# A change to a kernel

A Trainium2 kernel in raw Bass. Each change is traced through the code before it is run; then its result is given, and at the end why.

## The inputs

From the reference program:

~~~python
kernel_name = 'mk_vit_tower_postln_d1_tok_img256_r4_887709'
~~~

The reference program's inputs, by name, type and shape:

~~~text
x: float32 [4, 64, 128, 64]
L0_tok_W: float32 [64, 1152]
L0_attn_Wq: float32 [64, 64]
L0_attn_bq: float32 [64]
L0_attn_Wk: float32 [64, 64]
L0_attn_bk: float32 [64]
L0_attn_Wv: float32 [64, 64]
L0_attn_bv: float32 [64]
L0_ffn_Wq_pk: float32 [64, 512]
L0_ffn_pk_keys: float32 [2, 64, 8, 32]
L0_ffn_Wq: float32 [64, 512]
L0_ffn_keys_table: float32 [32768, 64]
L0_ffn_values_table: float32 [32768, 64]
L0_ffn_Wo: float32 [512, 64]
~~~

## The kernel

This version passes the check below. Parts that the changes do not touch are left out, as marked.

~~~python
from contextlib import ExitStack
import concourse.bass as bass
from concourse import mybir
F32, F16, BF16, U32 = mybir.dt.float32, mybir.dt.float16, mybir.dt.bfloat16, mybir.dt.uint32
ALU = mybir.AluOpType
ACT = mybir.ActivationFunctionType
AX_X = mybir.AxisListType.X
B, C, T, V = 4, 64, 128, 64
PATCH, STRIDE = 16, 8
N = T // STRIDE
S = V * N
P = 128
TPB = S // P
TILES = B * TPB
VT = P // N
D = 64
FREQS = PATCH // 2 + 1
H, NK, TOPK, DK = 8, 64, 16, 32
NKV = NK * NK
KV = 2 * D
SCALE = D ** -0.5
EPS = 1e-5
NEWTON = 3
NORM_STEPS = 4 + 3 * NEWTON
FRONT_STEPS = 3 + NORM_STEPS
ROUTE_STEPS = 17
NEG = -1e30
LOW = -3e38
SLOTS = 3
DENSE = 2
GH = H - DENSE
CHUNKS = NKV // P
PAIRS = CHUNKS // 2
PAIRS_AT = {3: (0, 4), 4: (4, 10), 5: (10, PAIRS)}
DENSE_STEPS = 11
GROUP = 4
LANES = 4
BLOCKS = [(0, 1, 16), (1, 1, 8), (2, 2, 5), (4, 4, 3), (8, 8, 1)]
CAND = sum(nr * nc_ for _, nr, nc_ in BLOCKS)
PLACES = -(-CAND // 8) * 8
MID = NKV // 2
def build(nc, x, w_tok, w_qkv, w_pk, keys, w_q, table, w_o, dft, ident_d, mask_d, iota_d, rank_d, select_d, hbase_d, out):
    with ExitStack() as ctx:
        def sb(name, shape, dt=F32):
            return ctx.enter_context(nc.sbuf_tensor(name, shape, dt))
        def ps(name, shape):
            return ctx.enter_context(nc.psum_tensor(name, shape, F32))
        def sem(name):
            return ctx.enter_context(nc.semaphore(name))
        ident = sb("ident", [P, P])
        identb = sb("identb", [P, P], BF16)
        mask = sb("mask", [P, S - P + S], BF16)
# ... lines 53 to 63 left out
        v1 = sb("v1", [P, TPB, D])
        kT = sb("kT", [D, H, S])
        vs = sb("vs", [P, TPB, H, D])
        xin = sb("xin", [P, T * VT])
        hT = sb("hT", [D + 1, P])
# ... lines 69 to 97 left out
        G = sb("G", [P, SLOTS, TOPK, KV])
        dense = sb("dense", [P, DENSE, CHUNKS, KV])
        wtok = dense[0:4 * FREQS].rearrange("p g c d -> p (g c) d")
        inv_sum = sb("inv_sum", [P, DENSE])
        zerob = sb("zerob", [P, DENSE * KV], BF16)
        dense_sum = sb("dense_sum", [P, DENSE * KV])
        stack = sb("stack", [P, DENSE, 2 * NK])
        picks = sb("picks", [P, DENSE, 2 * NK])
# ... lines 106 to 113 left out
        kvn = [sb(f"kvn_{i}", [P, KV]) for i in range(2)]
        qT = sb("qT", [D, H, P])
# ... lines 116 to 119 left out
        on = sb("on", [P, H * D])
        oT = sb("oT", [P, 4, P])
        col2 = [sb(f"col2_{i}", [P, 4]) for i in range(2)]
# ... lines 123 to 125 left out
        psS = ps("psS", [P, S])
        psT = ps("psT", [P, S])
        psA = ps("psA", [P, S])
        psO = ps("psO", [P, 512])
        psF = ps("psF", [D, P])
# ... lines 131 to 157 left out
        kv_summed = sem("kv_summed")
        v_ready = sem("v_ready")
        kT_done = sem("kT_done")
        kT_ready = sem("kT_ready")
        qT_done = sem("qT_done")
        qT_ready = sem("qT_ready")
        s2_done = sem("s2_done")
        max2_ready = sem("max2_ready")
        p2_ready = sem("p2_ready")
        p2T_done = sem("p2T_done")
        p2T_ready = sem("p2T_ready")
        pv2_done = sem("pv2_done")
        o_ready = sem("o_ready")
# ... lines 171 to 180 left out
        mix_step = sem("mix_step")
        scores_step = sem("scores_step")
# ... lines 183 to 192 left out
        pair_summed = sem("pair_summed")
        sums_taken = sem("sums_taken")
# ... lines 195 to 204 left out
        block = ctx.enter_context(nc.Block())
        def tile_in_batch(t):
            return t % TPB
        def own(engine):
            engine.sem_inc(own_waits, 1)
        @block.sync
        def _(sp):
            def load_x(t):
                src = x[bass.ds(t, 1)].rearrange("o c s v -> (o c) s v")
                view = xin[:].rearrange("p (s v) -> p s v", v=VT)
                sp.dma_start(view[0:C], src).then_inc(x_loaded, 16)
                sp.dma_start(view[C:P, 0:T - STRIDE], src[:, STRIDE:T]).then_inc(x_loaded, 16)
                sp.dma_start(view[C:P, T - STRIDE:T],
                             src[:, T - 1:T].broadcast_to([C, STRIDE, VT])).then_inc(x_loaded, 16)
# ... lines 219 to 231 left out
            def store(t):
                sp.wait_ge(y_ready, t + 1)
                own(sp)
                sp.dma_start(out[bass.ds(t, 1)].rearrange("o p d -> (o p) d"), yo[:]).then_inc(stored, 16)
                sp.wait_ge(stored, 16 * t + 16)
                sp.sem_inc(yo_free, 1)
# ... lines 238 to 245 left out
        def _(pool):
            nc.gpsimd.memset(vs[:], 0.0)
            nc.gpsimd.memset(kT[:], 0.0).then_inc(zeroed, 1)
            def gathers(t, first):
                for h in range(GH):
                    if h % GROUP == 0:
                        pool.wait_ge(routed, 2 * t + h // GROUP + 1)
                    if not (first and h < SLOTS):
                        pool.wait_ge(rows_used, GH * t + h - SLOTS + 1)
                    own(pool)
                    for k in range(TOPK):
                        pool.indirect_dma_start(
                            G[:, h % SLOTS, k, :], None, table,
                            bass.IndirectOffsetOnAxis(idx[:, h, k:k + 1], 0),
                        ).then_inc(gathered[h % SLOTS], 16)
# ... lines 261 to 264 left out
        def _(pe):
            def scores_T(probs, done):
                for j in range(TPB):
                    last = pe.transpose(psT[:, j * P:(j + 1) * P], probs[:, j * P:(j + 1) * P], ident[:])
                last.then_inc(done, 1)
            def masked_scores(t, dst, q, k, done):
                for i in range(2):
                    cols = dst[:, i * 512:(i + 1) * 512]
                    at = (TPB - 1) * P + i * 512 - tile_in_batch(t) * P
                    pe.matmul(cols, q, k[:, i * 512:(i + 1) * 512], start=True, stop=False)
                    last = pe.matmul(cols, identb[:], mask[:, bass.ds(at, 512)], start=False, stop=True)
                last.then_inc(done, 1)
            pe.wait_ge(c_loaded, 16 * (2 + len(consts)))
            for o in range(D):
                pe.matmul(psS[:, o * STRIDE:(o + 1) * STRIDE], wtok[:, o, :], dftm[:], start=True, stop=True)
# ... lines 280 to 282 left out
            pe.wait_ge(prep_act, 1)
            def front_tokens(t):
                pe.wait_ge(x_loaded, 48 * t + 48)
                xv = xin[:].rearrange("p (n s v) -> p s v n", s=STRIDE, v=VT)
                for s in range(STRIDE):
                    last = pe.matmul(psA[0:D, 0:P], weff[:, s, :], xv[:, s], start=(s == 0), stop=(s == STRIDE - 1))
                last.then_inc(tok_done, 1)
                pe.wait_ge(hT_ready, t + 1)
                pe.matmul(psA[0:D, 128:256], wqkv[:, 0, :], hT[:], start=True, stop=True)
                pe.matmul(psA[0:D, 256:384], wqkv[:, 1, :], hT[:], start=True, stop=True)
                pe.matmul(psA[:, 384:448], hT[:], wqkv[:, 2, :], start=True, stop=True)
                pe.transpose(psA[:, 448:512], hT[0:D, :], ident[0:D, 0:D]).then_inc(proj_done, 1)
            def front_attention(t):
                pe.wait_ge(qkv_ready, t + 1)
                masked_scores(t, psA, q1T[:], k1T[:], s1_done)
                pe.wait_ge(p1_ready, t + 1)
                scores_T(prob1, p1T_done)
                pe.wait_ge(p1T_ready, t + 1)
                for j in range(TPB):
                    last = pe.matmul(psA[:, 0:D], pT1[:, j * P:(j + 1) * P], v1[:, j, :],
                                     start=(j == 0), stop=(j == TPB - 1))
                last.then_inc(pv1_done, 1)
            def front_scores(t):
                pe.wait_ge(x1_ready, t + 1)
                own(pe)
                pe.transpose(psA[0:D, 128:256], x1[:], ident[:]).then_inc(x1T_done, 1)
                pe.wait_ge(x1T_ready, t + 1)
                for j in range(2):
                    last = pe.matmul(psA[:, j * 512:(j + 1) * 512], x1T[:], msim[:, j * 512:(j + 1) * 512],
                                     start=True, stop=True)
                last.then_inc(sims_done, 1)
                pe.wait_ge(sims_ready, t + 1)
            def queries(t):
                for h in range(H):
                    last = pe.matmul(psT[0:D, h * P:(h + 1) * P], wffq[:, h * D:(h + 1) * D], x1T[:],
                                     start=True, stop=True)
                last.then_inc(qT_done, 1)
                pe.wait_ge(qT_ready, t + 1)
            def dense_turn(t):
                pe.wait_ge(picks_ready, t + 1)
                for g in range(DENSE):
                    pe.transpose(psT[:, g * P:(g + 1) * P], stack[:, g, :], ident[:])
                    last = pe.transpose(psT[:, (DENSE + g) * P:(DENSE + g + 1) * P], picks[:, g, :], ident[:])
                last.then_inc(picksT_done, 1)
                pe.wait_ge(picksT_ready, t + 1)
            def dense_pairs(t, h, first_tile):
                first, end = PAIRS_AT[h]
                half = DENSE * P
                def score(q):
                    n = PAIRS * t + q
                    if not (first_tile and q == 0):
                        pe.wait_ge(exp_ready, n)
                        pe.wait_ge(wT_ready, n)
                    for c in range(2):
                        rows = select[:, 2 * q + c, :]
                        for i in range(3):
                            pe.matmul(psA[:, c * half:(c + 1) * half], rows, parts[i][:], start=(i == 0), stop=(i == 2))
                        last = pe.matmul(psA[:, (2 + c) * half:(3 + c) * half], rows, picksT[:], start=True, stop=True)
                    last.then_inc(pair_scored, 1)
                if first == 0:
                    pe.wait_ge(parts_ready, t + 1)
                    if first_tile:
                        pe.wait_ge(dense_loaded, 16 * DENSE)
                pe.wait_ge(o_ready, H * t + h - 1)
                score(first)
                pe.matmul(psO[:, 256:512], identb[:], zerob[:], start=True, stop=False)
                for q in range(first, end):
                    if q + 1 < end:
                        score(q + 1)
                    pe.wait_ge(wT_ready, PAIRS * t + q + 1)
                    for c in range(2):
                        for g in range(DENSE):
                            at = (DENSE * c + g) * P
                            last = pe.matmul(psO[:, 256 + g * KV:256 + (g + 1) * KV], wT[:, q % 2, at:at + P],
                                             dense[:, g, 2 * q + c, :],
                                             start=False, stop=False)
                    if q == end - 1:
                        last = pe.matmul(psO[:, 256:512], identb[:], zerob[:], start=False, stop=True)
                    last.then_inc(pair_summed, 1)
            def slot(new, old, first_tile=False):
                if old:
                    t, h = old
                    pe.wait_ge(p2_ready, H * t + h + 1)
                    scores_T(prob, p2T_done)
                    pe.wait_ge(p2T_ready, H * t + h + 1)
                    if not (first_tile and h == 0):
                        pe.wait_ge(o_ready, H * t + h)
                    if h in PAIRS_AT:
                        pe.wait_ge(sums_taken, len(PAIRS_AT) * t + list(PAIRS_AT).index(h) + 1)
                    for j in range(TPB):
                        last = pe.matmul(psO[:, h % 2 * D:(h % 2 + 1) * D], pT[:, j * P:(j + 1) * P], vs[:, j, h, :],
                                         start=(j == 0), stop=(j == TPB - 1))
                    last.then_inc(pv2_done, 1)
                if new:
                    t, h = new
                    pe.wait_ge(kv_summed, H * t + h + 1)
                    own(pe)
                    pe.transpose(psF[:], kvn[h % 2][:, 0:D], ident[:]).then_inc(kT_done, 1)
                    pe.wait_ge(kT_ready, H * t + h + 1)
                    pe.wait_ge(v_ready, H * t + h + 1)
                    masked_scores(t, psS, qT[:, h, :], kT[:, h, :], s2_done)
            def back(t):
                pe.wait_ge(o_ready, H * t + H)
                for c in range(4):
                    last = pe.transpose(psT[:, c * P:(c + 1) * P], on[:, c * P:(c + 1) * P], ident[:])
                last.then_inc(oT_done, 1)
                pe.wait_ge(oT_ready, t + 1)
                for c in range(4):
                    last = pe.matmul(psO[:, 2 * D:3 * D], oT[:, c, :], wo[:, c, :], start=(c == 0), stop=(c == 3))
                last.then_inc(wo_done, 1)
            def tile(t, first_tile=False, last_tile=False):
                for h in range(H):
                    slot((t, h), (t, h - 1) if h else None if first_tile else (t - 1, H - 1), first_tile)
                    if h == 1 and not first_tile:
                        back(t - 1)
                    if h == 3:
                        dense_turn(t)
                    if not last_tile:
                        if h == 1:
                            front_tokens(t + 1)
                        if h == 2:
                            front_attention(t + 1)
                        if h == 3:
                            front_scores(t + 1)
                        if h == 7:
                            queries(t + 1)
                    if h in PAIRS_AT:
                        dense_pairs(t, h, first_tile)
            front_tokens(0)
            front_attention(0)
            front_scores(0)
            queries(0)
            tile(0, first_tile=True)
            with pe.Fori(1, TILES - 1) as t:
                tile(t)
            tile(TILES - 1, last_tile=True)
            slot(None, (TILES - 1, H - 1))
            back(TILES - 1)
        @block.scalar
        def _(act):
            act.wait_ge(prep_pe, 1)
            nc.scalar.copy(weff[:].rearrange("p s o -> p o s"), psS[:, 0:512].rearrange("p (o s) -> p o s", s=STRIDE))
            nc.scalar.copy(msim[:], psT[0:D, :])
            act.wait_ge(zeroed, 4)
            nc.scalar.copy(mask[:, 0:S], prob1[:])
            nc.scalar.copy(mask[:, S:], pT1[:, 0:S - P])
            nc.scalar.copy(select[:].rearrange("p c m -> p (c m)"), onehots[:].rearrange("p g c k -> p (g c k)"))
            nc.scalar.copy(identb[:], ident[:]).then_inc(prep_act, 1)
            def front_tokens(t):
                j = tile_in_batch(t)
                act.wait_ge(tok_done, t + 1)
                nc.scalar.copy(hT[0:D, :], psA[0:D, 0:P]).then_inc(hT_ready, 1)
                act.wait_ge(proj_done, t + 1)
                nc.scalar.mul(q1T[:], psA[0:D, 128:256], SCALE)
                nc.scalar.copy(k1T[:, bass.ds(j * P, P)], psA[0:D, 256:384])
                nc.scalar.copy(v1[:, bass.ds(j, 1), :].rearrange("p o d -> p (o d)"), psA[:, 384:448])
                nc.scalar.copy(hn[:], psA[:, 448:512]).then_inc(qkv_ready, 1)
            def front_attention(t):
                act.wait_ge(max1_ready, t + 1)
                nc.scalar.activation(prob1[:], psA[:], ACT.Exp, bias=col[:, 1:2], accum_out=col[:, 2:3]).then_inc(p1_ready, 1)
                act.wait_ge(p1T_done, t + 1)
                nc.scalar.copy(pT1[:], psT[:]).then_inc(p1T_ready, 1)
            def front_scores(t):
                act.wait_ge(x1T_done, t + 1)
                nc.scalar.copy(x1T[:], psA[0:D, 128:256]).then_inc(x1T_ready, 1)
                act.wait_ge(sims_done, t + 1)
                nc.scalar.copy(sims[:].rearrange("p a h k -> p (a h k)"), psA[:]).then_inc(sims_ready, 1)
            def route_keys(t, r):
                act.wait_ge(cc_ready, 2 * t + r + 1)
                nc.scalar.copy(ccm[:, :, 0:CAND, :], cc[:, :, :, None].broadcast_to([P, GROUP, CAND, TOPK])).then_inc(ccm_ready, 1)
            def route_pairs(t, r):
                act.wait_ge(fd_ready, 2 * t + r + 1)
                nc.scalar.activation(fe[:], fd[:], ACT.Exp).then_inc(fe_ready, 1)
            def queries(t):
                act.wait_ge(qT_done, t + 1)
                nc.scalar.mul(qT[:].rearrange("p h q -> p (h q)"), psT[0:D, :], SCALE).then_inc(qT_ready, 1)
            def slot(new, old):
                if old:
                    t, h = old
                    c = col2[h % 2]
                    act.wait_ge(max2_ready, H * t + h + 1)
                    nc.scalar.activation(prob[:], psS[:], ACT.Exp, bias=c[:, 1:2], accum_out=c[:, 2:3]).then_inc(p2_ready, 1)
                    act.wait_ge(p2T_done, H * t + h + 1)
                    nc.scalar.copy(pT[:], psT[:]).then_inc(p2T_ready, 1)
                if new:
                    t, h = new
                    act.wait_ge(kv_summed, H * t + h + 1)
                    nc.scalar.copy(vs[:, bass.ds(tile_in_batch(t), 1), h, :].rearrange("p o d -> p (o d)"),
                                   kvn[h % 2][:, D:KV]).then_inc(v_ready, 1)
                    act.wait_ge(kT_done, H * t + h + 1)
                    nc.scalar.copy(kT[:, h, bass.ds(tile_in_batch(t) * P, P)], psF[:]).then_inc(kT_ready, 1)
            def dense_turn(t):
                act.wait_ge(picksT_done, t + 1)
                nc.scalar.copy(stackT[:], psT[:, 0:DENSE * P])
                nc.scalar.copy(parts[0][:], psT[:, 0:DENSE * P])
                nc.scalar.copy(picksT[:], psT[:, DENSE * P:2 * DENSE * P]).then_inc(picksT_ready, 1)
            def dense_pairs(t, h):
                for q in range(*PAIRS_AT[h]):
                    act.wait_ge(pair_scored, PAIRS * t + q + 1)
                    nc.scalar.activation(expT[:, q % 2, :], psA[:, 0:2 * DENSE * P], ACT.Exp).then_inc(exp_ready, 1)
            def back(t):
                act.wait_ge(oT_done, t + 1)
                nc.scalar.copy(oT[:].rearrange("p c q -> p (c q)"), psT[:, 0:512]).then_inc(oT_ready, 1)
            def tile(t, first_tile=False, last_tile=False):
                for h in range(H):
                    slot((t, h), (t, h - 1) if h else None if first_tile else (t - 1, H - 1))
                    if h == 0:
                        route_pairs(t, 1)
                    if h == 1 and not first_tile:
                        back(t - 1)
                    if h == 3:
                        dense_turn(t)
                    if not last_tile:
                        if h == 1:
                            front_tokens(t + 1)
                        if h == 2:
                            front_attention(t + 1)
                        if h == 3:
                            front_scores(t + 1)
                    if h in PAIRS_AT:
                        dense_pairs(t, h)
                    if not last_tile:
                        if h == 4 or h == 7:
                            route_keys(t + 1, 0 if h == 4 else 1)
                        if h == 5:
                            route_pairs(t + 1, 0)
                        if h == 7:
                            queries(t + 1)
            front_tokens(0)
            front_attention(0)
            front_scores(0)
            queries(0)
            route_keys(0, 0)
            route_pairs(0, 0)
            route_keys(0, 1)
            tile(0, first_tile=True)
            with act.Fori(1, TILES - 1) as t:
                tile(t)
            tile(TILES - 1, last_tile=True)
            slot(None, (TILES - 1, H - 1))
            back(TILES - 1)
        @block.vector
        def _(dve):
            def steps(s, per_call, call, first=0, last=None):
                k = [first]
                def link(ins):
                    k[0] += 1
                    assert k[0] <= per_call
                    ins.then_inc(s, 1)
                    dve.wait_ge(s, per_call * call + k[0])
                    return ins
                def closed():
                    assert k[0] == (per_call if last is None else last), k
                return link, closed
            nc.vector.memset(wtok, 0.0).then_inc(wtok_zeroed, 1)
            nc.vector.memset(k1T[:], 0.0).then_inc(zeroed, 1)
# ... lines 539 to 542 left out
            def norm(link, y, c, dst):
                link(nc.vector.bn_stats(c[:, 4:10], y[:]))
                own(dve)
                link(nc.vector.bn_aggr(c[:, 10:12], c[:, 4:10]))
                v, y0, t = c[:, 13:14], c[:, 12:13], c[:, 14:15]
                link(nc.vector.tensor_scalar(v, c[:, 11:12], EPS, None, ALU.add))
                link(nc.vector.tensor_scalar(y0.bitcast(U32), v.bitcast(U32), -0.5, float(0x5F3759DF), ALU.mult, ALU.add))
                for _ in range(NEWTON):
                    link(nc.vector.scalar_tensor_tensor(out=t, in0=v, scalar=y0, in1=y0, op0=ALU.mult, op1=ALU.mult))
                    link(nc.vector.tensor_scalar(t, t, -0.5, 1.5, ALU.mult, ALU.add))
                    link(nc.vector.tensor_scalar(y0, y0, t, None, ALU.mult))
                return nc.vector.tensor_scalar(dst[:], y[:], c[:, 10:11], c[:, 12:13], ALU.subtract, ALU.mult)
            def row_max(link, scores, c):
                link(nc.vector.tensor_reduce(c[:, 0:1], scores[:], AX_X, ALU.max))
                return nc.vector.tensor_scalar(c[:, 1:2], c[:, 0:1], -1.0, None, ALU.mult)
            def front_attention(t):
                link, closed = steps(front_step, FRONT_STEPS, t, 0, 1)
                dve.wait_ge(s1_done, t + 1)
                row_max(link, psA, col).then_inc(max1_ready, 1)
                closed()
            def front_scores(t):
                link, closed = steps(front_step, FRONT_STEPS, t, 1)
                dve.wait_ge(p1_ready, t + 1)
                link(nc.vector.reciprocal(col[:, 3:4], col[:, 2:3]))
                dve.wait_ge(pv1_done, t + 1)
                link(nc.vector.scalar_tensor_tensor(out=y1[:], in0=psA[:, 0:D], scalar=col[:, 3:4], in1=hn[:],
                                                    op0=ALU.mult, op1=ALU.add))
                norm(link, y1, col, x1).then_inc(x1_ready, 1)
                closed()
            rows = [(a, g) for a in range(2) for g in range(GROUP)]
            def route_keys(t, r):
                link, closed = steps(route_step, ROUTE_STEPS, 2 * t + r, 0, 6)
                if r == 0:
                    dve.wait_ge(sims_ready, t + 1)
                    own(dve)
                for a, g in rows:
                    last = nc.vector.max(rs[:, a, g, 0:8], sims[:, a, GROUP * r + g, :])
                link(last)
                own(dve)
                for a, g in rows:
                    nc.vector.max_index(ri[:, a, g, 0:8], rs[:, a, g, 0:8], sims[:, a, GROUP * r + g, :])
                for a, g in rows:
                    last = nc.vector.match_replace(rest[:, a, g, :], rs[:, a, g, 0:8], sims[:, a, GROUP * r + g, :], LOW)
                link(last)
                own(dve)
                for a, g in rows:
                    last = nc.vector.max(rs[:, a, g, 8:16], rest[:, a, g, :])
                link(last)
                own(dve)
                for a, g in rows:
                    last = nc.vector.max_index(ri[:, a, g, 8:16], rs[:, a, g, 8:16], rest[:, a, g, :])
                link(last)
                link(nc.vector.tensor_scalar(code1[:], ri[:, 1], float(NK), float(-MID), ALU.mult, ALU.add))
                def pairs(dst, row, column):
                    at = 0
                    for r0, nr, n_c in BLOCKS:
                        shape = [P, GROUP, nr, n_c]
                        ins = nc.vector.tensor_tensor(
                            dst[:, :, at:at + nr * n_c].rearrange("p g (r c) -> p g r c", c=n_c),
                            row[:, :, r0:r0 + nr, None].broadcast_to(shape),
                            column[:, :, None, 0:n_c].broadcast_to(shape), ALU.add)
                        at += nr * n_c
                    return ins
                pairs(cc, ri[:, 0], code1[:]).then_inc(cc_ready, 1)
                link(pairs(cs, rs[:, 0], rs[:, 1]))
                closed()
            def route_pairs(t, r):
                link, closed = steps(route_step, ROUTE_STEPS, 2 * t + r, 6, 11)
                own(dve)
                for g in range(GROUP):
                    last = nc.vector.max(fs[:, g, 0:8], cs[:, g, :])
                link(last)
                own(dve)
                for g in range(GROUP):
                    nc.vector.max_index(pos[:, g, 0:8], fs[:, g, 0:8], cs[:, g, :])
                for g in range(GROUP):
                    last = nc.vector.match_replace(cs2[:, g, :], fs[:, g, 0:8], cs[:, g, :], LOW)
                link(last)
                own(dve)
                for g in range(GROUP):
                    last = nc.vector.max(fs[:, g, 8:16], cs2[:, g, :])
                link(last)
                nc.vector.tensor_tensor(fd[:], fs[:], fs[:, :, 0:1].broadcast_to([P, GROUP, TOPK]),
                                        ALU.subtract).then_inc(fd_ready, 1)
                for g in range(GROUP):
                    last = nc.vector.max_index(pos[:, g, 8:16], fs[:, g, 8:16], cs2[:, g, :])
                link(last)
                link(nc.vector.tensor_copy(posh[:], pos[:]))
                closed()
            def route_rows(t, r):
                link, closed = steps(route_step, ROUTE_STEPS, 2 * t + r, 11)
                n_g = GROUP - DENSE * r
                heads = slice(GROUP * r, GROUP * r + n_g)
                shape = [P, GROUP, PLACES, TOPK]
                link(nc.vector.tensor_tensor(eq, posh[:, :, None, :].broadcast_to(shape),
                                             iota[:, None, 0:PLACES, :].broadcast_to(shape), ALU.is_equal))
                dve.wait_ge(ccm_ready, 2 * t + r + 1)
                link(nc.vector.tensor_tensor(eq, eq, ccm[:], ALU.mult))
                dve.wait_ge(fe_ready, 2 * t + r + 1)
                nc.vector.tensor_reduce(fsum[:, 0, :], fe[:], AX_X, ALU.add)
                n = PLACES
                for _ in range(3):
                    n //= 2
                    link(nc.vector.tensor_tensor(eq[:, :, 0:n, :], eq[:, :, 0:n, :], eq[:, :, n:2 * n, :], ALU.add))
                nc.vector.reciprocal(fsum[:, 1, :], fsum[:, 0, :])
                link(nc.vector.tensor_reduce(picked[:], eq[:, :, 0:n, :].rearrange("p g c k -> p g k c"), AX_X, ALU.add))
                if r == 1:
                    nc.vector.tensor_copy(inv_sum[:], fsum[:, 1, n_g:GROUP])
                nc.vector.tensor_tensor(wgt[:, heads, :], fe[:, 0:n_g], fsum[:, 1, 0:n_g, None].broadcast_to([P, n_g, TOPK]),
                                        ALU.mult)
                nc.vector.tensor_tensor(idx[:, heads, :], picked[:, 0:n_g], hbase[:, heads, :], ALU.add).then_inc(routed, 1)
                closed()
            def dense_picks(t):
                link, closed = steps(dense_step, DENSE_STEPS, t, 0, 9)
                g0 = GROUP - DENSE
                link(nc.vector.tensor_scalar(digit[:], picked[:, g0:], 1.0 / NK, MID / NK - (NK - 1) / (2 * NK),
                                             ALU.mult, ALU.add))
                link(nc.vector.tensor_scalar(digit[:], digit[:], 12582912.0, None, ALU.add))
                nc.vector.tensor_copy(pick_keys[:, 1], ri[:, 0, g0:])
                link(nc.vector.tensor_scalar(pick_keys[:, 0], digit[:], -12582912.0, None, ALU.add))
                for b in range(2):
                    shape = [P, DENSE, NK]
                    nc.vector.tensor_tensor(stack[:, :, b * NK:(b + 1) * NK], sims[:, 1 - b, GH:H, :],
                                            rs[:, 1 - b, g0:, 0:1].broadcast_to(shape), ALU.subtract)
                shape = [P, 2 * DENSE, NK, TOPK]
                keys_of = pick_keys[:].rearrange("p b g k -> p (b g) k")
                link(nc.vector.tensor_tensor(onehots[:], keys_of[:, :, None, :].broadcast_to(shape),
                                             iota[:, None, :, :].broadcast_to(shape), ALU.is_equal))
                ranks = onehots[:, DENSE:2 * DENSE]
                link(nc.vector.tensor_tensor(ranks, ranks, rank_code[:, None, None, :].broadcast_to([P, DENSE, NK, TOPK]),
                                             ALU.mult))
                n = TOPK
                for _ in range(3):
                    n //= 2
                    link(nc.vector.tensor_tensor(onehots[:, :, :, 0:n], onehots[:, :, :, 0:n], onehots[:, :, :, n:2 * n],
                                                 ALU.add))
                for b in range(2):
                    of = onehots[:, b * DENSE:(b + 1) * DENSE]
                    last = nc.vector.tensor_tensor(picks[:, :, b * NK:(b + 1) * NK], of[:, :, :, 0], of[:, :, :, 1], ALU.add)
                link(last)
                dve.sem_inc(picks_ready, 1)
                closed()
            def dense_parts(t):
                link, closed = steps(dense_step, DENSE_STEPS, t, 9)
                dve.wait_ge(picksT_ready, t + 1)
                link(nc.vector.tensor_tensor(stackT[:], stackT[:], parts[0][:], ALU.subtract))
                link(nc.vector.tensor_copy(parts[1][:], stackT[:]))
                nc.vector.tensor_tensor(parts[2][:], stackT[:], parts[1][:], ALU.subtract).then_inc(parts_ready, 1)
                closed()
            def dense_pairs(t, h, first_tile):
                for q in range(*PAIRS_AT[h]):
                    n = PAIRS * t + q
                    dve.wait_ge(exp_ready, n + 1)
                    if not (first_tile and q < 2):
                        dve.wait_ge(pair_summed, n - 1)
                    nc.vector.scalar_tensor_tensor(out=wT[:, q % 2, :], in0=psA[:, 2 * DENSE * P:4 * DENSE * P],
                                                   scalar=TOPK + 0.5, in1=expT[:, q % 2, :],
                                                   op0=ALU.is_gt, op1=ALU.mult).then_inc(wT_ready, 1)
                first, end = PAIRS_AT[h]
                dve.wait_ge(pair_summed, PAIRS * t + end)
                sums = psO[:, 256:512]
                if first == 0:
                    nc.vector.tensor_copy(dense_sum[:], sums).then_inc(sums_taken, 1)
                else:
                    nc.vector.tensor_tensor(dense_sum[:], dense_sum[:], sums, ALU.add).then_inc(sums_taken, 1)
            def slot(new, old, older, meanwhile=None, first_tile=False):
                if old:
                    t, h = old
                    link, closed = steps(scores_step, 1, H * t + h)
                    dve.wait_ge(s2_done, H * t + h + 1)
                    row_max(link, psS, col2[h % 2]).then_inc(max2_ready, 1)
                    closed()
                if older:
                    t, h = older
                    c = col2[h % 2]
                    link, closed = steps(mix_step, 1, H * t + h)
                    dve.wait_ge(p2_ready, H * t + h + 1)
                    link(nc.vector.reciprocal(c[:, 3:4], c[:, 2:3]))
                    dve.wait_ge(pv2_done, H * t + h + 1)
                    nc.vector.tensor_scalar(on[:, h * D:(h + 1) * D], psO[:, h % 2 * D:(h % 2 + 1) * D], c[:, 3:4], None,
                                            ALU.mult).then_inc(o_ready, 1)
                    closed()
                if new and new[1] >= GH:
                    t, h = new
                    g = h - GH
                    dve.wait_ge(v_ready, H * t + h - 1)
                    dve.wait_ge(kT_done, H * t + h - 1)
                    nc.vector.tensor_scalar(kvn[h % 2][:], dense_sum[:, g * KV:(g + 1) * KV], inv_sum[:, g:g + 1],
                                            None, ALU.mult).then_inc(kv_summed, 1)
                elif new:
                    t, h = new
                    dve.wait_ge(routed, 2 * t + h // GROUP + 1)
                    dve.wait_ge(gathered[h % SLOTS], 16 * TOPK * (GH // SLOTS * t + h // SLOTS + 1))
                    link, closed = steps(sum_step, TOPK // LANES + 1, GH * t + h)
                    for k in range(TOPK):
                        row, w, to = G[:, h % SLOTS, k, :], wgt[:, h, k:k + 1], part[:, k % LANES, :]
                        if k < LANES:
                            last = nc.vector.tensor_scalar(to, row, w, None, ALU.mult)
                        else:
                            last = nc.vector.scalar_tensor_tensor(out=to, in0=row, scalar=w, in1=to,
                                                                  op0=ALU.mult, op1=ALU.add)
                        if k % LANES == LANES - 1:
                            link(last)
                    dve.sem_inc(rows_used, 1)
                    link(nc.vector.tensor_tensor(part[:, 0:2, :], part[:, 0:2, :], part[:, 2:4, :], ALU.add))
                    if not (first_tile and h < 2):
                        dve.wait_ge(v_ready, H * t + h - 1)
                        dve.wait_ge(kT_done, H * t + h - 1)
                    nc.vector.tensor_tensor(kvn[h % 2][:], part[:, 0, :], part[:, 1, :], ALU.add).then_inc(kv_summed, 1)
                    closed()
                if meanwhile:
                    meanwhile()
            def back(t):
                link, closed = steps(back_step, 1 + NORM_STEPS, t)
                dve.wait_ge(wo_done, t + 1)
                link(nc.vector.tensor_tensor(y2[:], psO[:, 2 * D:3 * D], x1c[:], ALU.add))
                dve.wait_ge(yo_free, t + 1)
                norm(link, y2, colb, yo).then_inc(y_ready, 1)
                closed()
            def tile(t, first_tile=False, last_tile=False):
                for h in range(H):
                    meanwhile = {0: lambda: route_pairs(t, 1), 1: lambda: route_rows(t, 1)}
                    if not last_tile:
                        meanwhile[5] = lambda: route_pairs(t + 1, 0)
                        meanwhile[6] = lambda: route_rows(t + 1, 0)
                        meanwhile[7] = lambda: route_keys(t + 1, 1)
                    slot((t, h), (t, h - 1) if h else None if first_tile else (t - 1, H - 1),
                         (t, h - 2) if h > 1 else None if first_tile else (t - 1, H - 2 + h), meanwhile.get(h), first_tile)
                    if h == 1 and not first_tile:
                        back(t - 1)
                    if h == 1:
                        dve.wait_ge(x1_ready, t + 1)
                        nc.vector.tensor_copy(x1c[:], x1[:])
                    if not last_tile:
                        if h == 2:
                            front_attention(t + 1)
                        if h == 3:
                            front_scores(t + 1)
                    if h == 2:
                        dense_picks(t)
                    if h == 3:
                        dense_parts(t)
                    if h in PAIRS_AT:
                        dense_pairs(t, h, first_tile)
                    if h == 4 and not last_tile:
                        route_keys(t + 1, 0)
            dve.wait_ge(c_loaded, 16 * (2 + len(consts)))
            front_attention(0)
            front_scores(0)
            route_keys(0, 0)
            route_pairs(0, 0)
            route_rows(0, 0)
            route_keys(0, 1)
            tile(0, first_tile=True)
            with dve.Fori(1, TILES - 1) as t:
                tile(t)
            tile(TILES - 1, last_tile=True)
            slot(None, (TILES - 1, H - 1), (TILES - 1, H - 2))
            slot(None, None, (TILES - 1, H - 1))
            back(TILES - 1)
def shape_constants():
    import numpy as np
    f = np.arange(FREQS)[:, None]
    rows = []
    for half in range(2):
        angle = 2 * np.pi * f * (np.arange(STRIDE)[None, :] + STRIDE * half) / PATCH
        rows += [np.cos(angle) / np.sqrt(PATCH), -np.sin(angle) / np.sqrt(PATCH)]
    dft = np.concatenate(rows, 0).astype(np.float32)
    ident = np.eye(P, dtype=np.float32)
    strip = np.where(np.arange(2 * S - P)[None, :] <= S - P + np.arange(P)[:, None], 0.0, NEG).astype(np.float32)
    iota = np.broadcast_to(np.arange(NK)[None, :, None], (P, NK, TOPK)).reshape(P, -1).astype(np.float16)
# ... lines 814 to 817 left out
    select = np.concatenate([row // NK == digit, row % NK == digit], 0).astype(np.float16)
    return dft, ident, strip, iota, ranks, select, hbase
def kernel(x, L0_tok_W, L0_attn_Wq, L0_attn_bq, L0_attn_Wk, L0_attn_bk, L0_attn_Wv, L0_attn_bv,
           L0_ffn_Wq_pk, L0_ffn_pk_keys, L0_ffn_Wq, L0_ffn_keys_table, L0_ffn_values_table, L0_ffn_Wo):
    import numpy as np
    import concourse.bacc as bacc
    from concourse.bass_utils import run_bass_kernel_spmd
    dft, ident, strip, iota, ranks, select, hbase = shape_constants()
    a = np.ascontiguousarray
    qkv = np.stack([np.concatenate([np.asarray(w), np.asarray(b)[None, :]], 0) for w, b in
                    ((L0_attn_Wq, L0_attn_bq), (L0_attn_Wk, L0_attn_bk), (L0_attn_Wv, L0_attn_bv))], 1)
    arrays = {
# ... lines 830 to 836 left out
        "w_o": a(L0_ffn_Wo),
        "dft": dft, "ident_d": ident, "mask_d": strip, "iota_d": iota, "rank_d": ranks,
        "select_d": select, "hbase_d": hbase,
    }
    nc = bacc.Bacc("TRN2", target_bir_lowering=False, num_devices=1)
    aps = {n: nc.dram_tensor(n, v.shape, mybir.dt.from_np(v.dtype), kind="ExternalInput").ap()
           for n, v in arrays.items()}
    out = nc.dram_tensor("out", (TILES, P, D), F32, kind="ExternalOutput").ap()
# ... lines 845 to 848 left out
~~~

## The check

Each version is built for the chip and then run in the instruction-level simulator with its race detector on. The run must end, and the outputs must be finite and agree with the reference within bounds. A version can fail by a data race, a semaphore race, a deadlock, NaN or inf, wrong values, a read of memory that it has not written, or a refusal by the build. The simulator fills memory that was never written with NaN and refuses most reads of bytes that still belong to an earlier tile.

## Change 1, to the kernel above

~~~diff
--- before.py
+++ after.py
@@ -31,7 +31,7 @@
 GH = H - DENSE
 CHUNKS = NKV // P
 PAIRS = CHUNKS // 2
-PAIRS_AT = {3: (0, 4), 4: (4, 10), 5: (10, PAIRS)}
+PAIRS_AT = {2: (0, 4), 3: (4, 8), 4: (8, 12), 5: (12, PAIRS)}
 DENSE_STEPS = 11
 GROUP = 4
 LANES = 4
@@ -360,10 +360,21 @@
                         last = pe.matmul(psO[:, 256:512], identb[:], zerob[:], start=False, stop=True)
                     last.then_inc(pair_summed, 1)
             def slot(new, old, first_tile=False):
+                if new:
+                    t, h = new
+                    pe.wait_ge(kv_summed, H * t + h + 1)
+                    own(pe)
+                    pe.transpose(psF[:], kvn[h % 2][:, 0:D], ident[:]).then_inc(kT_done, 1)
                 if old:
                     t, h = old
                     pe.wait_ge(p2_ready, H * t + h + 1)
                     scores_T(prob, p2T_done)
+                if new:
+                    t, h = new
+                    pe.wait_ge(kT_ready, H * t + h + 1)
+                    masked_scores(t, psS, qT[:, h, :], kT[:, h, :], s2_done)
+                if old:
+                    t, h = old
                     pe.wait_ge(p2T_ready, H * t + h + 1)
                     if not (first_tile and h == 0):
                         pe.wait_ge(o_ready, H * t + h)
@@ -373,14 +384,6 @@
                         last = pe.matmul(psO[:, h % 2 * D:(h % 2 + 1) * D], pT[:, j * P:(j + 1) * P], vs[:, j, h, :],
                                          start=(j == 0), stop=(j == TPB - 1))
                     last.then_inc(pv2_done, 1)
-                if new:
-                    t, h = new
-                    pe.wait_ge(kv_summed, H * t + h + 1)
-                    own(pe)
-                    pe.transpose(psF[:], kvn[h % 2][:, 0:D], ident[:]).then_inc(kT_done, 1)
-                    pe.wait_ge(kT_ready, H * t + h + 1)
-                    pe.wait_ge(v_ready, H * t + h + 1)
-                    masked_scores(t, psS, qT[:, h, :], kT[:, h, :], s2_done)
             def back(t):
                 pe.wait_ge(o_ready, H * t + H)
                 for c in range(4):
@@ -393,21 +396,20 @@
             def tile(t, first_tile=False, last_tile=False):
                 for h in range(H):
                     slot((t, h), (t, h - 1) if h else None if first_tile else (t - 1, H - 1), first_tile)
-                    if h == 1 and not first_tile:
-                        back(t - 1)
-                    if h == 3:
+                    if h == 0 and not last_tile:
+                        front_tokens(t + 1)
+                    if h == 1:
+                        if not first_tile:
+                            back(t - 1)
+                        if not last_tile:
+                            front_attention(t + 1)
                         dense_turn(t)
-                    if not last_tile:
-                        if h == 1:
-                            front_tokens(t + 1)
-                        if h == 2:
-                            front_attention(t + 1)
-                        if h == 3:
-                            front_scores(t + 1)
-                        if h == 7:
-                            queries(t + 1)
+                    if h == 2 and not last_tile:
+                        front_scores(t + 1)
                     if h in PAIRS_AT:
                         dense_pairs(t, h, first_tile)
+                    if h == 7 and not last_tile:
+                        queries(t + 1)
             front_tokens(0)
             front_attention(0)
             front_scores(0)
@@ -457,6 +459,13 @@
                 act.wait_ge(qT_done, t + 1)
                 nc.scalar.mul(qT[:].rearrange("p h q -> p (h q)"), psT[0:D, :], SCALE).then_inc(qT_ready, 1)
             def slot(new, old):
+                if new:
+                    t, h = new
+                    act.wait_ge(kv_summed, H * t + h + 1)
+                    nc.scalar.copy(vs[:, bass.ds(tile_in_batch(t), 1), h, :].rearrange("p o d -> p (o d)"),
+                                   kvn[h % 2][:, D:KV]).then_inc(v_ready, 1)
+                    act.wait_ge(kT_done, H * t + h + 1)
+                    nc.scalar.copy(kT[:, h, bass.ds(tile_in_batch(t) * P, P)], psF[:]).then_inc(kT_ready, 1)
                 if old:
                     t, h = old
                     c = col2[h % 2]
@@ -464,13 +473,6 @@
                     nc.scalar.activation(prob[:], psS[:], ACT.Exp, bias=c[:, 1:2], accum_out=c[:, 2:3]).then_inc(p2_ready, 1)
                     act.wait_ge(p2T_done, H * t + h + 1)
                     nc.scalar.copy(pT[:], psT[:]).then_inc(p2T_ready, 1)
-                if new:
-                    t, h = new
-                    act.wait_ge(kv_summed, H * t + h + 1)
-                    nc.scalar.copy(vs[:, bass.ds(tile_in_batch(t), 1), h, :].rearrange("p o d -> p (o d)"),
-                                   kvn[h % 2][:, D:KV]).then_inc(v_ready, 1)
-                    act.wait_ge(kT_done, H * t + h + 1)
-                    nc.scalar.copy(kT[:, h, bass.ds(tile_in_batch(t) * P, P)], psF[:]).then_inc(kT_ready, 1)
             def dense_turn(t):
                 act.wait_ge(picksT_done, t + 1)
                 nc.scalar.copy(stackT[:], psT[:, 0:DENSE * P])
@@ -486,26 +488,23 @@
             def tile(t, first_tile=False, last_tile=False):
                 for h in range(H):
                     slot((t, h), (t, h - 1) if h else None if first_tile else (t - 1, H - 1))
-                    if h == 0:
-                        route_pairs(t, 1)
-                    if h == 1 and not first_tile:
-                        back(t - 1)
-                    if h == 3:
+                    if h == 0 and not last_tile:
+                        front_tokens(t + 1)
+                    if h == 1:
+                        if not first_tile:
+                            back(t - 1)
+                        if not last_tile:
+                            front_attention(t + 1)
                         dense_turn(t)
-                    if not last_tile:
-                        if h == 1:
-                            front_tokens(t + 1)
-                        if h == 2:
-                            front_attention(t + 1)
-                        if h == 3:
-                            front_scores(t + 1)
+                    if h == 2 and not last_tile:
+                        front_scores(t + 1)
                     if h in PAIRS_AT:
                         dense_pairs(t, h)
                     if not last_tile:
+                        if h == 3 or h == 6:
+                            route_keys(t + 1, h // 3 - 1)
                         if h == 4 or h == 7:
-                            route_keys(t + 1, 0 if h == 4 else 1)
-                        if h == 5:
-                            route_pairs(t + 1, 0)
+                            route_pairs(t + 1, h // 3 - 1)
                         if h == 7:
                             queries(t + 1)
             front_tokens(0)
@@ -515,6 +514,7 @@
             route_keys(0, 0)
             route_pairs(0, 0)
             route_keys(0, 1)
+            route_pairs(0, 1)
             tile(0, first_tile=True)
             with act.Fori(1, TILES - 1) as t:
                 tile(t)
@@ -704,27 +704,13 @@
                 if first == 0:
                     nc.vector.tensor_copy(dense_sum[:], sums).then_inc(sums_taken, 1)
                 else:
+                    dve.wait_ge(sums_taken, len(PAIRS_AT) * t + list(PAIRS_AT).index(h))
                     nc.vector.tensor_tensor(dense_sum[:], dense_sum[:], sums, ALU.add).then_inc(sums_taken, 1)
-            def slot(new, old, older, meanwhile=None, first_tile=False):
-                if old:
-                    t, h = old
-                    link, closed = steps(scores_step, 1, H * t + h)
-                    dve.wait_ge(s2_done, H * t + h + 1)
-                    row_max(link, psS, col2[h % 2]).then_inc(max2_ready, 1)
-                    closed()
-                if older:
-                    t, h = older
-                    c = col2[h % 2]
-                    link, closed = steps(mix_step, 1, H * t + h)
-                    dve.wait_ge(p2_ready, H * t + h + 1)
-                    link(nc.vector.reciprocal(c[:, 3:4], c[:, 2:3]))
-                    dve.wait_ge(pv2_done, H * t + h + 1)
-                    nc.vector.tensor_scalar(on[:, h * D:(h + 1) * D], psO[:, h % 2 * D:(h % 2 + 1) * D], c[:, 3:4], None,
-                                            ALU.mult).then_inc(o_ready, 1)
-                    closed()
+            def slot(new, old, older, first_tile=False):
                 if new and new[1] >= GH:
                     t, h = new
                     g = h - GH
+                    dve.wait_ge(sums_taken, len(PAIRS_AT) * (t + 1))
                     dve.wait_ge(v_ready, H * t + h - 1)
                     dve.wait_ge(kT_done, H * t + h - 1)
                     nc.vector.tensor_scalar(kvn[h % 2][:], dense_sum[:, g * KV:(g + 1) * KV], inv_sum[:, g:g + 1],
@@ -750,8 +736,22 @@
                         dve.wait_ge(kT_done, H * t + h - 1)
                     nc.vector.tensor_tensor(kvn[h % 2][:], part[:, 0, :], part[:, 1, :], ALU.add).then_inc(kv_summed, 1)
                     closed()
-                if meanwhile:
-                    meanwhile()
+                if old:
+                    t, h = old
+                    link, closed = steps(scores_step, 1, H * t + h)
+                    dve.wait_ge(s2_done, H * t + h + 1)
+                    row_max(link, psS, col2[h % 2]).then_inc(max2_ready, 1)
+                    closed()
+                if older:
+                    t, h = older
+                    c = col2[h % 2]
+                    link, closed = steps(mix_step, 1, H * t + h)
+                    dve.wait_ge(p2_ready, H * t + h + 1)
+                    link(nc.vector.reciprocal(c[:, 3:4], c[:, 2:3]))
+                    dve.wait_ge(pv2_done, H * t + h + 1)
+                    nc.vector.tensor_scalar(on[:, h * D:(h + 1) * D], psO[:, h % 2 * D:(h % 2 + 1) * D], c[:, 3:4], None,
+                                            ALU.mult).then_inc(o_ready, 1)
+                    closed()
             def back(t):
                 link, closed = steps(back_step, 1 + NORM_STEPS, t)
                 dve.wait_ge(wo_done, t + 1)
@@ -761,31 +761,28 @@
                 closed()
             def tile(t, first_tile=False, last_tile=False):
                 for h in range(H):
-                    meanwhile = {0: lambda: route_pairs(t, 1), 1: lambda: route_rows(t, 1)}
-                    if not last_tile:
-                        meanwhile[5] = lambda: route_pairs(t + 1, 0)
-                        meanwhile[6] = lambda: route_rows(t + 1, 0)
-                        meanwhile[7] = lambda: route_keys(t + 1, 1)
                     slot((t, h), (t, h - 1) if h else None if first_tile else (t - 1, H - 1),
-                         (t, h - 2) if h > 1 else None if first_tile else (t - 1, H - 2 + h), meanwhile.get(h), first_tile)
-                    if h == 1 and not first_tile:
-                        back(t - 1)
+                         (t, h - 2) if h > 1 else None if first_tile else (t - 1, H - 2 + h), first_tile)
+                    if h == 0:
+                        dense_picks(t)
                     if h == 1:
+                        if not first_tile:
+                            back(t - 1)
                         dve.wait_ge(x1_ready, t + 1)
                         nc.vector.tensor_copy(x1c[:], x1[:])
-                    if not last_tile:
-                        if h == 2:
+                        if not last_tile:
                             front_attention(t + 1)
-                        if h == 3:
-                            front_scores(t + 1)
-                    if h == 2:
-                        dense_picks(t)
-                    if h == 3:
                         dense_parts(t)
+                    if h == 2 and not last_tile:
+                        front_scores(t + 1)
                     if h in PAIRS_AT:
                         dense_pairs(t, h, first_tile)
-                    if h == 4 and not last_tile:
-                        route_keys(t + 1, 0)
+                    if not last_tile:
+                        if h == 3 or h == 6:
+                            route_keys(t + 1, h // 3 - 1)
+                        if h == 4 or h == 7:
+                            route_pairs(t + 1, h // 3 - 1)
+                            route_rows(t + 1, h // 3 - 1)
             dve.wait_ge(c_loaded, 16 * (2 + len(consts)))
             front_attention(0)
             front_scores(0)
@@ -793,6 +790,8 @@
             route_pairs(0, 0)
             route_rows(0, 0)
             route_keys(0, 1)
+            route_pairs(0, 1)
+            route_rows(0, 1)
             tile(0, first_tile=True)
             with dve.Fori(1, TILES - 1) as t:
                 tile(t)
~~~

### Trace

1. Hunks, in order.
- `PAIRS_AT`: 16 pairs spread over h=2..5, four each.
- PE `slot`: order becomes transpose of `kvn` to `psF`, `scores_T` of old, `masked_scores` of new into `psS`, then the PV matmuls of old into `psO`. The PE wait on `v_ready` is gone.
- PE `tile`: `front_tokens` h=0, `back`, `front_attention` and `dense_turn` h=1, `front_scores` h=2.
- ACT `slot`: new (`vs`, `kT`) before old (`prob`, `pT`).
- ACT `tile`: same moves; `route_keys` h=3,6; `route_pairs` h=4,7; prologue gains `route_pairs(0, 1)`.
- DVE `dense_pairs`: self wait on `sums_taken`.
- DVE `slot`: new first, then old and older; `meanwhile` dropped; wait on `sums_taken` for h>=6.
- DVE `tile` and prologue: `dense_picks` h=0, `dense_parts` h=1, routing at 3/4 and 6/7, `route_pairs(0, 1)` and `route_rows(0, 1)` before tile 0.

2. Pair counts. CHUNKS = 4096/128 = 32, PAIRS = 16; ranges (0,4),(4,8),(8,12),(12,16) cover it. `sums_taken` gains 4 per tile. At h=3 the new wait is 4t+1, met by the copy at h=2. At h=6 it is 4(t+1), met by h=5. PE slot 3 (old h=2) waits 4t+1, and slot 6 (old h=5) waits 4t+4. All match.

3. Does the missing `v_ready` wait expose `vs`? PE slot h reads `vs[:, j, h-1, :]` after `p2T_ready` for head h-1. ACT issued `vs` of h-1 one slot earlier, and `pT` of h-1 later on the same queue. The Trainium skill (PSUM page) calls the ScalarE queue strict FIFO. Completion rests on the same pattern as `stackT` and `picksT`: three ACT copies, only the last increments, and DVE reads the first. In addition ACT's `exp` for h-1 waits `max2_ready`, behind `s2_done`, behind `kT_ready` of h-1, an increment on a later ACT instruction than the `vs` copy. Closed by `pe.wait_ge(p2T_ready, ...)`.

4. Slot cycle, middle trip t=3, h=4. DVE produces kv_summed 29. PE transposes; ACT copies `vs`, `kT`. DVE then waits s2_done 28, issued in PE slot 3, and raises max2_ready 28. ACT exponentiates head 3; PE transposes it, and kT_ready 29 lets `psS` be rewritten. DVE takes head 2: pv2_done 27 came from PE slot 3. PE then waits o_ready 27, produced there, and PV of head 3 follows. No cycle. First tile h=0 has neither old nor older. The tail `slot(None, (TILES - 1, H - 1), ...)` meets PE's final slot with the right counts.

5. `psS`: head 4 is written after `p2_ready` of head 3, itself after `row_max`. `psF`: the earlier transpose's reader is covered by PE's previous `kT_ready` wait. `pT`: its writer waits `p2T_done`, behind the prior PV on PE. `kvn[h % 2]` keeps its waits for head h-2.

6. `psO` is one bank. PV(h-1) waits `o_ready` for h-2; `dense_pairs` waits `H * t + h - 1`, which at h=2 is 8t+1, raised by DVE slot 2. DVE reads head h-1 only in slot h+1, after its own wait for `pair_summed`. The start flag at columns 256:512 clears bits, not the finished PV data. `back` writes 128:192 after o_ready 8t; the next PV waits for head 0 of tile t, which DVE stores after its `back`.

7. `psA`. `front_tokens(t+1)` at h=0 follows the prior tile's last pair; PE waited `wT_ready` for it, and that implies `exp_ready`. The projections are read before `qkv_ready`; slot 1 and `back` do not touch `psA`. PV1 stays in columns 0:64 through `dense_turn`, until DVE reads it at h=2 and raises `x1_ready`. `sims_ready` then precedes the first score. Pair q+1 waits for both readers of pair q. Nothing open here.

8. `sims`: ACT overwrites it for t+1 at h=2, while `dense_picks(t)` reads it at h=0. kv_summed of head 1 orders these, since DVE's links in `dense_picks` come before it. `picked`, `ri`, `rs` for r=1 are from h=6/7 of tile t-1, or from the prologue lines for tile 0; the next overwrite is at h=3 at the earliest. DVE issues `dense_picks` before `dense_parts`, so `dense_step` runs 0..9..11.

9. Routing counters: keys, pairs, rows for calls 0, 1, 2... run 0-6, 6-11, 11-17 in turn; `h // 3 - 1` gives r=0 at 3,4 and r=1 at 6,7. `ccm` rewritten by ACT waits `cc_ready`, after the earlier `route_rows`. `fe` likewise follows `fd_ready`. ACT's prologue pair call supplies `fe_ready` 2, which the DVE prologue consumes.

10. `wgt` and `idx` heads 0..3 are rewritten at h=4, after slot 3 waited for the last of those gathers; heads 4,5 at h=7, after slot 5. `inv_sum` is rewritten at h=7, after slot 7 used it. Heads 0..3 next need `routed` 2(t+1)+1, heads 4,5 need 2(t+1)+2: monotone.

11. h=1 and h=2 orders agree on all engines: slot, back, front_attention, dense_turn or parts; then front_scores, pairs. `x1c` is copied at h=1 before `x1` changes at h=2, and after `back(t - 1)` read it. `hn` is rewritten at h=0 after DVE used it one tile earlier, ordered by kv_summed.

12. Can `front_tokens(t + 1)` ahead of `back(t - 1)` hang? PE waits for x_loaded 48(t+1)+48, while `store` waits `y_ready`. The sync order of `load_x` and `store` is left out (238 to 245); a load queued behind that store would close a cycle. The printed lines do not show one. The left-out definition of `eq` may be a view of another buffer; that too is undecided.

13. Forecast: the printed waits cover each moved access, and the counts close. The riskiest new access is the PE read of `vs` without `v_ready`, closed by `p2T_ready` on the later ACT copy. The remaining risk is the unseen sync order, which would show as a hang. A pass is expected.

Verdict before the run: it passes the check (chance of passing: 75 in 100).

### Result

The version passed the check.

## Why change 1 passed

A near version failed with a data race:

~~~text
RaceCondition: Single-core race (core 0)
READ(dense_sum) without proper synchronization with prior op WRITE(dense_sum) which is DVE instruction #455, but this READ is only synchronized with DVE instructions through #454.
Prior Instruction I-3873 : DVE TensorTensor wait:S[pair_summed]>=16 out=[dt.float32@dense_sum_set:[[256, 128], [1, 256]]] in=[dt.float32@dense_sum_set:[[256, 128], [1, 256]], dt.float32@psO_set+256:[[512, 128], [1, 256]]] op=AluOpType.add  update:S[sums_taken]++1
[cut]
~~~

From that version to this one:

~~~diff
--- before.py
+++ after.py
@@ -705,4 +705,5 @@
                     nc.vector.tensor_copy(dense_sum[:], sums).then_inc(sums_taken, 1)
                 else:
+                    dve.wait_ge(sums_taken, len(PAIRS_AT) * t + list(PAIRS_AT).index(h))
                     nc.vector.tensor_tensor(dense_sum[:], dense_sum[:], sums, ALU.add).then_inc(sums_taken, 1)
             def slot(new, old, older, first_tile=False):
@@ -710,4 +711,5 @@
                     t, h = new
                     g = h - GH
+                    dve.wait_ge(sums_taken, len(PAIRS_AT) * (t + 1))
                     dve.wait_ge(v_ready, H * t + h - 1)
                     dve.wait_ge(kT_done, H * t + h - 1)
~~~

The easiest place to break is the DVE read of `dense_sum` that forms `kvn` for h=6. The change puts the `new` part of `slot` first. `dense_pairs` at h=5 ends with the add into `dense_sum`, and nothing else is issued at h=5, so the read follows it directly. The waits `v_ready` and `kT_done` there ask for 8t+5, which is head 4, so they do not cover the add.

In the starting kernel `row_max(link, psS, ...)` and the linked `reciprocal` stood between them. Their links waited on semaphores of later DVE instructions.

The line that now holds it is `dve.wait_ge(sums_taken, len(PAIRS_AT) * (t + 1))`: four increments per tile, the fourth from the h=5 add. The near version lacks it. Its message names the prior write as a DVE TensorTensor on `dense_sum` waiting `pair_summed` >= 16, which is the h=5 add of tile 0. The reader is cut from the message; likely it is the h=6 `tensor_scalar`, the next read of `dense_sum`.

The rule comes from the message: a DVE read must be synchronised with the earlier DVE write. The Trainium skill's VectorE page agrees that the DRAIN does not make a same-engine read-after-write safe. Chip effect of the near version: not run.

The trace in hindsight. Step 2 came nearest to the deciding point: it counted "At h=6 it is 4(t+1), met by h=5", and that recounts correctly. It checked only that the wait can be met. No step asked what orders the `dense_sum` read after the add once `row_max` moved behind it, and step 13 ranked the `vs` read as riskiest instead. So the outcome was right with the main risk left unargued.

Step 12 rested on left-out lines, the sync order of `load_x` and `store` and the definition of `eq`. The pass settles in the simulator that neither stops this version. Step 3's reasoning on `vs` without `v_ready` also agrees with the clean race check.

To carry over. When a reordering on the Vector engine moves a read ahead of linked instructions, check whether those links were what ordered it after an earlier write by the same engine, and find the wait that replaces them.
